# A change to a kernel

A Trainium2 kernel in raw Bass. Each change is traced through the code before it is run; then its result is given, and at the end why.

## The inputs

From the reference program:

~~~python
kernel_name = 'mk_xattn_seq_d1_seqx_r4_1e631f'
~~~

The reference program's inputs, by name, type and shape:

~~~text
x: float32 [32, 256, 256]
ctx_768: float32 [32, 256, 192]
L0_xattn_ln1_g: float32 [256]
L0_xattn_ln1_b: float32 [256]
L0_xattn_ln2_g: float32 [256]
L0_xattn_ln2_b: float32 [256]
L0_xattn_ln3_g: float32 [256]
L0_xattn_ln3_b: float32 [256]
L0_xattn_sa_wq: float32 [256, 1024]
L0_xattn_sa_wk: float32 [256, 1024]
L0_xattn_sa_wv: float32 [256, 1024]
L0_xattn_sa_wo: float32 [1024, 256]
L0_xattn_sa_bo: float32 [256]
L0_xattn_ca_wq: float32 [256, 1024]
L0_xattn_ca_wk: float32 [192, 1024]
L0_xattn_ca_wv: float32 [192, 1024]
L0_xattn_ca_wo: float32 [1024, 256]
L0_xattn_ca_bo: float32 [256]
L0_xattn_ff_w1: float32 [256, 2048]
L0_xattn_ff_b1: float32 [2048]
L0_xattn_ff_w2: float32 [1024, 256]
L0_xattn_ff_b2: float32 [256]
~~~

## The kernel

This version passes the check below. Parts that the changes do not touch are left out, as marked.

~~~python
from contextlib import ExitStack
from concourse import mybir
F32 = mybir.dt.float32
F32R = mybir.dt.float32r
ALU = mybir.AluOpType
ACT = mybir.ActivationFunctionType
AX_X = mybir.AxisListType.X
P = 128
D = 256
DK = D // P
S = 256
IT = S // P
H = 16
DH = 64
DA = H * DH
PAIRS = H // 2
HALF = PAIRS // 2
STEPS = PAIRS // 2
RING = 4
BLK = 32
NB = P // BLK
ROWS = 2 * IT
BANKS = 3
MOVES = 16 * NB * NB
STAGES = 4
EPS = 1e-5
SCALE = DH ** -0.5
DFF = 4 * D
FT = DFF // P
WCOLS = 2048
FILL, START, STEADY, LAST, DRAIN = ("nxt",), ("cur", "nxt"), ("prv", "cur", "nxt"), ("prv", "cur"), ("prv",)
LEFT, RIGHT = slice(0, DH), slice(DH, 2 * DH)
STEP_UNITS = (
    ((("v", 0, 0), "cur"), (("qk", 2), "cur"), (("qk", 3), "cur"), (("v", 0, 1), "cur")),
    ((("qk", 4), "cur"), (("qk", 5), "cur"), (("wo", 0), "prv")),
    ((("x",), "nxt"), (("v", 1, 0), "cur"), (("qk", 6), "cur"), (("qk", 7), "cur"), (("v", 1, 1), "cur")),
    ((("qk", 0), "nxt"), (("qk", 1), "nxt"), (("wo", 1), "prv")),
)
ORDER = [user for step in STEP_UNITS for user in step]
assert len(ORDER) % BANKS == 0 and len(STEP_UNITS) == STEPS
def bank_of(unit):
    return [u for u, _ in ORDER].index(unit) % BANKS
def user_before(t, unit, batches):
    place = [u for u, _ in ORDER].index(unit)
    if not isinstance(t, int):
        place -= BANKS
        u, part = ORDER[place]
        return u, batch_of(t - 1 if place < 0 else t, part)
    while t >= -1:
        place -= BANKS
        if place < 0:
            place, t = place + len(ORDER), t - 1
        u, part = ORDER[place]
        if t >= -1 and 0 <= batch_of(t, part) < batches:
            return u, batch_of(t, part)
    return None
def attended(t, n, parts):
    part, step = ("prv", n + 2) if n < 2 else ("cur", n - 2)
    return (batch_of(t, part), step) if part in parts else None
def batch_of(t, part):
    return t - 1 if part == "prv" else t if part == "cur" else t + 1
def at_least(eng, sem, value):
    if not (isinstance(value, int) and value <= 0):
        eng.wait_ge(sem, value)
def over_batches(eng, batches, iteration, unroll=1, first=1):
    iteration(-1, FILL, 1)
    iteration(0, START, 0)
    for t in range(1, first):
        iteration(t, STEADY, t % 2)
    with eng.Fori(first, batches - unroll, unroll) as t:
        for i in range(unroll):
            iteration(t + i if i else t, STEADY, (first + i) % 2)
    iteration(batches - 1, LAST, 1)
    iteration(batches, DRAIN, 0)
def block_kernel(nc, x, ctx, ln1_g, ln1_b, ln2_g, ln2_b, ln3_g, ln3_b, sa_wq, sa_wk, sa_wv, sa_wo, sa_bo,
                 ca_wq, ca_wk, ca_wv, ca_wo, ca_bo, ff_w1, ff_b1, ff_w2, ff_b2, out):
    B = x.shape[0]
    DC = ctx.shape[1]
    stack = ExitStack()
    with stack:
        def sb(name, shape, dt=F32):
            return stack.enter_context(nc.sbuf_tensor(name, shape, dt))
        def psum(name, shape):
            return stack.enter_context(nc.psum_tensor(name, shape, F32))
        def sem(name):
            return stack.enter_context(nc.semaphore(name))
        x_sa = nc.dram_tensor("x_sa_dram", (B, S, D), F32).ap()
        x_ca = nc.dram_tensor("x_ca_dram", (B, S, D), F32).ap()
        s_ps = psum("s_ps", [P, 2, 2, IT * S])
        unit_ps = psum("unit_ps", [P, BANKS, 2 * S])
# ... lines 91 to 94 left out
        ln_gain = sb("ln_gain", [P, 3, DK])
        ln_bias = sb("ln_bias", [P, 3, DK])
# ... lines 97 to 103 left out
        ctx_in = sb("ctx_in", [P, DK, S])
# ... lines 105 to 114 left out
        hT = sb("hT", [P, DK, S])
# ... lines 116 to 124 left out
        blocks = sb("blocks", [P, 2, 2, NB, IT * ROWS * BLK])
        pT = sb("pT", [P, 2, 2, NB, IT * ROWS * BLK])
# ... lines 127 to 130 left out
        PARAMS = 16 * 8
        const_ready = sem("const_ready")
        ident_zero = sem("ident_zero")
        norm_ld = sem("norm_ld")
        param_ld = sem("param_ld")
# ... lines 136 to 152 left out
        class AttentionPass(NormSemaphores):
            def __init__(self, name, norm, x_in, x_to, has_ctx, weights, w0, before):
                super().__init__(name)
                self.norm, self.x_in, self.x_to, self.weights, self.w0, self.before = norm, x_in, x_to, weights, w0, before
# ... lines 157 to 178 left out
                self.wo_done = sem(f"{name}_wo_done")
            def bank_free(self, eng, t, unit):
                user = user_before(t, unit, B)
                if user:
# ... lines 183 to 191 left out
        class FeedForwardPass(NormSemaphores):
            def __init__(self, name, norm, x_in):
                super().__init__(name)
                self.norm, self.x_in, self.has_ctx = norm, x_in, False
                self.h_done = sem(f"{name}_h_done")
                self.p_full = sem(f"{name}_p_full")
                self.gate_done = sem(f"{name}_gate_done")
                self.hid_done = sem(f"{name}_hid_done")
                self.u_hi = sem(f"{name}_u_hi")
                self.u_lo = sem(f"{name}_u_lo")
                self.w2_full = sem(f"{name}_w2_full")
                self.y_done = sem(f"{name}_y_done")
# ... lines 204 to 207 left out
        after = {sa: ca, ca: ff}
# ... lines 209 to 212 left out
        def w_pieces(n):
            w = staged[n][0]
            if w.shape[0] == P:
                return [(w, slice(0, P), slice(0, WCOLS))]
            if w.shape[0] == DC:
                last = slice(DA, 2 * DA)
                return [(w[0:P, :], slice(0, P), slice(0, DA)), (w[P:, :], LEFT, last), (w[P:, :], RIGHT, last)]
            return [(w.rearrange("(k p) n -> p k n", p=P), slice(0, P), slice(0, WCOLS))]
        def weights_after(ph):
            return range(ph.w0 + 4, min(ph.w0 + 8, len(staged)))
        def splits(ph, n, parts):
            place = {(START, 0): [2, 3]} if not ph.before else {(START, 0): [3]}
            return [ph.w0 + k for k in place.get((parts, n), [])]
        def splits_before(ph, n, parts):
            return [ph.w0, ph.w0 + 1] if (parts, n) == (FILL, STEPS - 1) and not ph.before else []
        def splits_after(ph, n, parts):
            return [weights_after(ph)[n]] if parts == DRAIN and n < 3 else []
        def next_norm(ph, t, parts):
            if parts == LAST and ph in after:
                return after[ph], 0
            return (ph, t + 1) if "nxt" in parts and not (parts == FILL and ph is not sa) else None
        def tiles(a):
            return a.rearrange("(i p) d -> p i d", p=P)
        def f32(a):
            return a.bitcast(F32)
        block = stack.enter_context(nc.Block())
        @block.sync
        def _(sp):
            def load_weight(n):
                if n >= STAGES:
                    sp.wait_ge(w_done, n - STAGES + 1)
                for w, rows, cols in w_pieces(n):
                    dst = w_stage[rows, n % STAGES, cols]
                    if len(w.shape) == 3:
                        dst = dst.rearrange("p (k n) -> p k n", k=w.shape[1])
                    sp.dma_start(dst, w).then_inc(stage_ld[n % STAGES], 16)
            def load_inputs(ph, b):
                at_least(sp, ph.ln_done, b)
                if ph is ff:
                    sp.wait_ge(ca.stored, 16 * (b + 1))
                sp.dma_start(x_ln[:], tiles(ph.x_in[b])).then_inc(ph.x_ld, 16)
            def load_context(ph, b):
                at_least(sp, ph.ctx_lo, 2 * b)
                sp.dma_start(ctx_in[:, 0, :], ctx[b, 0:P, :]).then_inc(ph.ctx_ld, 16)
                sp.dma_start(ctx_in[LEFT, 1, :], ctx[b, P:, :]).then_inc(ph.ctx_ld, 16)
                sp.dma_start(ctx_in[RIGHT, 1, :], ctx[b, P:, :]).then_inc(ph.ctx_ld, 16)
            def attention(ph):
                def move_blocks(b, n):
                    sp.wait_ge(ph.blocks_done, b * PAIRS + 2 * n + 2)
                    for i in range(NB):
                        for j in range(NB):
                            sp.dma_start(pT[j * BLK:(j + 1) * BLK, n % 2, :, i, :],
                                         blocks[i * BLK:(i + 1) * BLK, n % 2, :, j, :]).then_inc(ph.pt_ld[n % 2], 16)
                def iteration(t, parts, _parity):
                    if (norm := next_norm(ph, t, parts)) and norm[0].has_ctx:
                        load_context(*norm)
                    if parts == START:
                        for n in weights_after(ph):
                            load_weight(n)
                    for n in range(STEPS):
                        if n == 3 and "prv" in parts:
                            sp.wait_ge(ph.wo_done, 2 * t)
                            sp.dma_start(tiles(ph.x_to[t - 1]), x_out[:]).then_inc(ph.stored, 16)
                        if "cur" in parts:
                            move_blocks(t, n)
                            if n == 1:
                                at_least(sp, ph.xrb_done, t)
                                sp.dma_start(x_res[:], tiles(ph.x_in[t])).then_inc(ph.res_ld, 16)
                over_batches(sp, B, iteration, first=2)
            def load_norm(i, g, b, landed):
                sp.dma_start(ln_gain[:, i, :], g.rearrange("(k p) -> p k", p=P), allow_slow_non_contiguous=True).then_inc(landed, 16)
                sp.dma_start(ln_bias[:, i, :], b.rearrange("(k p) -> p k", p=P), allow_slow_non_contiguous=True).then_inc(landed, 16)
            load_inputs(sa, 0)
            load_norm(0, ln1_g, ln1_b, norm_ld)
# ... lines 287 to 290 left out
            sp.dma_start(b1_col[:], ff_b1.rearrange("(k p) -> p k", p=P),
                         allow_slow_non_contiguous=True).then_inc(param_ld, 16)
            for i, b in enumerate((sa_bo, ca_bo, ff_b2)):
                sp.dma_start(out_bias[:, i, :], b.unsqueeze(0).broadcast_to([P, D])).then_inc(param_ld, 16)
            for ph in passes:
                attention(ph)
            def iteration(t, parts, _parity):
                if "nxt" in parts and parts != FILL:
                    load_inputs(ff, t + 1)
                if "prv" in parts:
                    sp.wait_ge(ff.y_done, IT * t)
                    sp.dma_start(tiles(out[t - 1]), x_out[:]).then_inc(ff.stored, 16)
                    sp.wait_ge(ff.stored, 16 * t)
                if "cur" in parts:
                    at_least(sp, ff.xrb_done, t)
                    sp.dma_start(x_res[:], tiles(x_ca[t])).then_inc(ff.res_ld, 16)
            over_batches(sp, B, iteration, unroll=2)
            sp.wait_ge(ff.stored, 16 * B)
        @block.tensor
        def _(pe):
            def three(a_hi, a_lo, b_hi, b_lo):
                return [(a_hi, b_hi), (a_hi, b_lo), (a_lo, b_hi)]
            def product(dst, terms, start=True, stop=True):
                for n, (a, b) in enumerate(terms):
                    last = nc.tensor.matmul(dst, a, b, start=start and n == 0, stop=stop and n == len(terms) - 1)
                return last
            def attention(ph):
                def scores(t, m):
                    g = t * PAIRS + m
                    r = m % RING
                    if m % 2 == 0:
                        pe.wait_ge(ph.qk_lo, g + 2)
                    at_least(pe, ph.exp_done, g - 1)
                    for it in range(IT):
                        rows = slice(it * P, (it + 1) * P)
                        for n, (q, k) in enumerate(((qk_hi, qk_hi), (qk_hi, qk_lo), (qk_lo, qk_hi))):
                            for hd, part in enumerate((LEFT, RIGHT)):
                                last = nc.tensor.matmul(s_ps[:, m % 2, hd, it * S:(it + 1) * S], q[part, r, 0, rows],
                                                        k[part, r, 1, :], start=n == 0, stop=n == 2)
                    last.then_inc(ph.s_full, 1)
                def attend(b, n):
                    pe.wait_ge(ph.pt_ld[n % 2], MOVES * (2 * b + n // 2 + 1))
                    pe.wait_ge(ph.v_done, 4 * b + (2 if n < STEPS // 2 else 4))
                    at_least(pe, ph.a_lo_done, b * STEPS + n)
                    for i in range(2):
                        p = pT[:, n % 2, i, :, :].rearrange("p a (j h i c) -> p j h i a c", j=IT, h=2, i=IT)
                        for jt in range(IT):
                            for hd, part in enumerate((LEFT, RIGHT)):
                                last = nc.tensor.matmul(o_ps[part, i, :], v_f[:, jt, 2 * (2 * n + i) + hd, :], p[:, jt, hd],
                                                        start=jt == 0, stop=jt == IT - 1)
                    last.then_inc(ph.o_full, 1)
                def projection(slot, cols, side, tokens):
                    terms = []
                    for k in range(DK):
                        w = slice(k * DA + cols.start, k * DA + cols.stop)
                        if side == 1 and k == DK - 1:
                            terms += [(w_hi[:, slot, w], hT_hi[:, side, k, tokens]), (w_lo[:, slot, w], hT_hi[:, side, k, tokens])]
                        else:
                            terms += three(w_hi[:, slot, w], w_lo[:, slot, w], hT_hi[:, side, k, tokens], hT_lo[:, side, k, tokens])
                    return terms
                def run_unit(t, parts, unit, part):
                    b = batch_of(t, part)
                    bank = unit_ps[:, bank_of(unit), :]
                    ph.bank_free(pe, t, unit)
                    if unit[0] == "qk":
                        m = unit[1]
                        if m == 0:
                            if parts == FILL:
                                pe.wait_ge(w_done, ph.w0 + 2)
                            pe.wait_ge(ph.x_lo, b + 1)
                            if ph.has_ctx:
                                pe.wait_ge(ph.ctx_lo, 2 * (b + 1))
                        cols = slice(m * P, (m + 1) * P)
                        product(bank[:, 0:S], projection(0, cols, 0, slice(0, S)))
                        product(bank[:, S:2 * S], projection(1, cols, ph.kv, slice(0, S))).then_inc(ph.qk_full, 1)
                    elif unit[0] == "v":
                        _, c, jt = unit
                        if parts == START and (c, jt) == (0, 0):
                            pe.wait_ge(w_done, ph.w0 + 3)
                        rows = slice(jt * P, (jt + 1) * P)
                        cols = slice(c * HALF * P, (c + 1) * HALF * P)
                        product(bank, [(h, w) for w, h in projection(2, cols, ph.kv, rows)]).then_inc(ph.v_full, 1)
                    elif unit[0] == "wo":
                        half = unit[1]
                        pe.wait_ge(ph.a_lo_done, b * STEPS + 2 * half + 2)
                        for it in range(IT):
                            rows = slice(it * P, (it + 1) * P)
                            last = product(bank[:, it * D:(it + 1) * D],
                                           [term for m in range(half * HALF, (half + 1) * HALF)
                                            for term in three(a_hi[:, m, rows], a_lo[:, m, rows], w_hi[:, 3, m * D:(m + 1) * D],
                                                              w_lo[:, 3, m * D:(m + 1) * D])])
                        last.then_inc(ph.wo_full, 1)
                    else:
                        pe.wait_ge(ph.ln_done, b + 1)
                        for k in range(DK):
                            for it in range(IT):
                                last = nc.tensor.transpose(bank[:, k * S + it * P:k * S + (it + 1) * P],
                                                           x_n[:, it, k * P:(k + 1) * P], ident[:])
                        last.then_inc(ph.x_full, 1)
                def iteration(t, parts, _parity):
                    if parts == FILL and ph.before:
                        pe.wait_ge(ph.before.wo_done, 2 * B)
                    for n in range(STEPS):
                        if "cur" in parts:
                            scores(t, 2 * n)
                            scores(t, 2 * n + 1)
                        if behind := attended(t, n, parts):
                            attend(*behind)
                        for unit, part in STEP_UNITS[n]:
                            if part in parts:
                                run_unit(t, parts, unit, part)
                    if parts == START:
                        pe.wait_ge(w_done, ph.w0 + 4)
                over_batches(pe, B, iteration, first=2)
            pe.wait_ge(const_ready, 4)
            for ph in passes:
                attention(ph)
            def hidden(t, m, parity):
                g = t * FT + m
                if m == 0:
                    pe.wait_ge(ff.x_lo, t + 1)
                at_least(pe, ff.hid_done, g - 3)
                for half in range(2):
                    cols = slice(half * DFF + m * P, half * DFF + (m + 1) * P)
                    last = product(s_ps[:, m % 4 // 2, m % 2, half * S:(half + 1) * S],
                                   [term for k in range(DK) for term in three(w_hi[:, k, cols], w_lo[:, k, cols],
                                                                              hT_hi[:, parity, k, :], hT_lo[:, parity, k, :])])
                last.then_inc(ff.p_full, 1)
            def down(b, m):
                pe.wait_ge(ff.u_lo, b * FT + m + 1)
                if m == 0:
                    at_least(pe, ff.y_done, IT * b)
                for it, bank in enumerate((unit_ps[:, 0, :], unit_ps[:, 1, :])):
                    rows = slice(it * P, (it + 1) * P)
                    last = product(bank[:, 0:D], three(a_hi[:, m, rows], a_lo[:, m, rows],
                                                       w_hi[:, 2, m * D:(m + 1) * D], w_lo[:, 2, m * D:(m + 1) * D]),
                                   start=m == 0, stop=m == FT - 1)
                    if m == FT - 1:
                        last.then_inc(ff.w2_full, 1)
            def iteration(t, parts, parity):
                if parts == FILL:
                    pe.wait_ge(ca.wo_done, 2 * B)
                if parts == START:
                    pe.wait_ge(w_done, len(staged) - 1)
                for m in range(FT):
                    if "cur" in parts:
                        hidden(t, m, parity)
                    if m == FT - 4 and "nxt" in parts:
                        pe.wait_ge(ff.ln_done, t + 2)
                        at_least(pe, ff.h_done, t + 1)
                        for k in range(DK):
                            for it in range(IT):
                                last = nc.tensor.transpose(unit_ps[:, 2, k * S + it * P:k * S + (it + 1) * P],
                                                           x_n[:, it, k * P:(k + 1) * P], ident[:])
                        last.then_inc(ff.x_full, 1)
                    if m < 2 and "prv" in parts:
                        down(t - 1, m + FT - 2)
                    if m == 2 and parts == START:
                        pe.wait_ge(w_done, len(staged))
                    if m >= 2 and "cur" in parts:
                        down(t, m - 2)
            over_batches(pe, B, iteration, unroll=2)
        @block.scalar
        def _(act):
            def split_weight(n):
                act.wait_ge(stage_ld[n % STAGES], 16 * sum(len(w_pieces(k)) for k in range(n % STAGES, n + 1, STAGES)))
                _, scale, slot = staged[n]
                nc.scalar.activation(w_hi[:, slot, :], w_stage[:, n % STAGES, :], ACT.Copy, scale=scale).then_inc(w_hi_done, 1)
            def load_rows(ph, b):
                at_least(act, ph.ln_done, b)
                if ph is not sa:
                    act.wait_ge((sa if ph is ca else ca).stored, 16 * (b + 1))
                act.dma_start(x_ln[:], tiles(ph.x_in[b])).then_inc(ph.x_ld, 16)
            def normalise(ph, b):
                act.wait_ge(ph.x_ld, 16 * (b + 1))
                act.wait_ge(ph.rstd_ready, b + 1)
                at_least(act, ph.x_full, b)
                for it in range(IT):
                    op = nc.scalar.activation(x_n[:, it, :], x_ln[:, it, :], ACT.Identity, bias=ln_shift[:, it:it + 1],
                                              scale=rstd[:, it:it + 1])
                op.then_inc(ph.ln_done, 1)
            def attention(ph):
                def exponentials(t, m):
                    act.wait_ge(ph.max_done, t * PAIRS + m + 1)
                    at_least(act, ph.blocks_done, t * PAIRS + m - 1)
                    for r in range(ROWS):
                        op = nc.scalar.activation(probs[:, m % 2, r, :], s_ps[:, m % 2, r // IT, r % IT * S:(r % IT + 1) * S],
                                                  ACT.Exp, bias=neg_max[:, m % RING, r:r + 1],
                                                  accum_out=row_sum[:, m % RING, r:r + 1])
                    op.then_inc(ph.exp_done, 1)
                def attended_hi(b, n):
                    act.wait_ge(ph.o_full, b * STEPS + n + 1)
                    if n % 2 == 0:
                        at_least(act, ph.wo_full, 2 * b - 2 + n // 2 + 1)
                    nc.scalar.copy(a_hi[:, 2 * n:2 * n + 2, :], o_ps[:]).then_inc(ph.a_hi_done, 1)
                def scale_shift(b):
                    act.wait_ge(ph.x_full, b + 1)
                    at_least(act, ph.x_lo, b)
                    bank = unit_ps[:, bank_of(("x",)), :]
                    for k in range(DK):
                        op = nc.scalar.activation(hT[:, k, :], bank[:, k * S:(k + 1) * S], ACT.Identity,
                                                  bias=ln_bias[:, ph.norm, k:k + 1], scale=ln_gain[:, ph.norm, k:k + 1])
                    op.then_inc(ph.h_done, 1)
                def split_inputs(b):
                    at_least(act, ph.v_full, 4 * b)
                    act.wait_ge(ph.h_done, b + 1)
                    nc.scalar.copy(hT_hi[:, 0, :, :], hT[:]).then_inc(ph.x_hi, 1)
                    if ph.has_ctx:
                        act.wait_ge(ph.ctx_ld, 48 * (b + 1))
                        at_least(act, ph.ctx_lo, 2 * b)
                        nc.scalar.copy(hT_hi[:, 1, :, :], ctx_in[:]).then_inc(ph.ctx_hi, 1)
                def split_unit(t, unit, part):
                    b = batch_of(t, part)
                    bank = unit_ps[:, bank_of(unit), :]
                    if unit[0] == "qk":
                        act.wait_ge(ph.qk_full, b * PAIRS + unit[1] + 1)
                        nc.scalar.copy(qk_hi[:, unit[1] % RING, :, :],
                                       bank.rearrange("p (a s) -> p a s", a=2)).then_inc(ph.qk_hi, 1)
                    elif unit[0] == "v":
                        _, c, jt = unit
                        act.wait_ge(ph.v_full, 4 * b + 2 * c + jt + 1)
                        at_least(act, ph.o_full, b * STEPS - 2 + 2 * c)
                        nc.scalar.copy(v_f[:, jt, c * PAIRS:(c + 1) * PAIRS, :],
                                       bank.rearrange("p (h d) -> p h d", d=DH)).then_inc(ph.v_done, 1)
                def iteration(t, parts, _parity):
                    norm = next_norm(ph, t, parts)
                    if norm and parts != FILL:
                        if norm[0] is not ph:
                            act.wait_ge(ph.ln_done, B)
                        load_rows(*norm)
                    if parts == FILL and not ph.before:
                        act.wait_ge(norm_ld, 16 * 2)
                    if parts == START and not ph.before:
                        act.wait_ge(param_ld, PARAMS)
                    for n in range(STEPS):
                        for k in splits_before(ph, n, parts):
                            split_weight(k)
                        if n == 2 and norm:
                            normalise(*norm)
                        if n == 3 and "nxt" in parts:
                            split_inputs(t + 1)
                        if "cur" in parts:
                            exponentials(t, 2 * n)
                        for k in splits(ph, n, parts):
                            split_weight(k)
                        if behind := attended(t, n, parts):
                            attended_hi(*behind)
                        if n == 2 and "nxt" in parts:
                            scale_shift(t + 1)
                        if "cur" in parts:
                            exponentials(t, 2 * n + 1)
                        for unit, part in STEP_UNITS[n]:
                            if part in parts:
                                split_unit(t, unit, part)
                        for k in splits_after(ph, n, parts):
                            if n == 0:
                                act.wait_ge(ph.v_full, 4 * B)
                            split_weight(k)
                over_batches(act, B, iteration, first=2)
            for ph in passes:
                attention(ph)
            act.wait_ge(param_ld, PARAMS)
            def gelu(t, m):
                g = t * FT + m
                act.wait_ge(ff.p_full, g + 1)
                at_least(act, ff.hid_done, g - 1)
                nc.scalar.activation(gate[:, m % 2, :], s_ps[:, m % 4 // 2, m % 2, S:2 * S], ACT.Gelu,
                                     bias=b1_col[:, FT + m:FT + m + 1]).then_inc(ff.gate_done, 1)
            def hidden_hi(t, m):
                act.wait_ge(ff.hid_done, t * FT + m + 1)
                nc.scalar.copy(a_hi[:, m, :], hid[:, m % 2, :]).then_inc(ff.u_hi, 1)
            def iteration(t, parts, parity):
                for m in range(FT):
                    if "cur" in parts:
                        gelu(t, m)
                        if m:
                            hidden_hi(t, m - 1)
                        if m == FT - 1:
                            hidden_hi(t, m)
                    if m == FT - 3 and "nxt" in parts:
                        act.wait_ge(ff.h_done, t + 2)
                        nc.scalar.copy(hT_hi[:, 1 - parity, :, :], hT[:]).then_inc(ff.x_hi, 1)
            over_batches(act, B, iteration, unroll=2)
        @block.vector
        def _(dve):
            def split_weight(n):
                dve.wait_ge(w_hi_done, n + 1)
                _, scale, slot = staged[n]
                nc.vector.scalar_tensor_tensor(w_lo[:, slot, :], w_stage[:, n % STAGES, :], scale, f32(w_hi[:, slot, :]),
                                               ALU.mult, ALU.subtract).then_inc(w_done, 1)
            def norm_statistics(ph, b):
                dve.wait_ge(ph.x_ld, 16 * (b + 1))
                for it in range(IT):
                    op = nc.vector.bn_stats(bn[:, it, :], x_ln[:, it, :])
                op.then_inc(ph.bn_done, 1)
            def norm_moments(ph, b):
                for it in range(IT):
                    op = nc.vector.bn_aggr(mean_var[:, it, :], bn[:, it, :])
                op.then_inc(ph.stats_done, 1)
            def normalise(ph, b):
                dve.wait_ge(ph.stats_done, b + 1)
                dve.wait_ge(ph.rstd_ready, b + 1)
                for it in range(IT):
                    op = nc.vector.tensor_scalar(x_n[:, it, :], x_ln[:, it, :], mean_var[:, it, 0:1], rstd[:, it:it + 1],
                                                 ALU.subtract, ALU.mult)
                op.then_inc(ph.ln_done, 1)
            def scale_shift(ph, k, src):
                return nc.vector.tensor_scalar(hT[:, k, :], src, ln_gain[:, ph.norm, k:k + 1], ln_bias[:, ph.norm, k:k + 1],
                                               ALU.mult, ALU.add)
            def attention(ph):
                def maxima(t, m):
                    dve.wait_ge(ph.s_full, t * PAIRS + m + 1)
                    nc.vector.tensor_reduce(neg_max[:, m % RING, :], s_ps[:, m % 2, :, :].rearrange("p h (i j) -> p (h i) j", j=S),
                                            AX_X, ALU.max, negate=True).then_inc(ph.max_done, 1)
                def invert_sums(t, m):
                    dve.wait_ge(ph.exp_done, t * PAIRS + m + 1)
                    nc.vector.reciprocal(row_inv[:, m % RING, :], row_sum[:, m % RING, :]).then_inc(ph.inv_done, 1)
                def transpose_blocks(t, m):
                    n = m // 2
                    dve.wait_ge(ph.norm_done, t * PAIRS + m + 1)
                    if m % 2 == 0:
                        at_least(dve, ph.pt_ld[n % 2], MOVES * (2 * t + n // 2))
                    nc.vector.transpose(blocks[:, n % 2, m % 2, :, :].rearrange("p b (j r c) -> p r j b c", j=IT, c=BLK),
                                        probs[:, m % 2, :, :].rearrange("p r (j b c) -> p r j b c", j=IT, c=BLK)
                                        ).then_inc(ph.blocks_done, 1)
                def attended_lo(b, n):
                    dve.wait_ge(ph.a_hi_done, b * STEPS + n + 1)
                    nc.vector.tensor_tensor(a_lo[:, 2 * n:2 * n + 2, :], o_ps[:], f32(a_hi[:, 2 * n:2 * n + 2, :]),
                                            ALU.subtract).then_inc(ph.a_lo_done, 1)
                def qk_remainders(b, m):
                    dve.wait_ge(ph.qk_hi, b * PAIRS + m + 1)
                    nc.vector.tensor_tensor(qk_lo[:, m % RING, :, :],
                                            unit_ps[:, bank_of(("qk", m)), :].rearrange("p (a s) -> p a s", a=2),
                                            f32(qk_hi[:, m % RING, :, :]), ALU.subtract).then_inc(ph.qk_lo, 1)
                def project_out(b, half):
                    dve.wait_ge(ph.wo_full, 2 * b + half + 1)
                    if half == 0:
                        dve.wait_ge(ph.xrb_done, b + 1)
                        at_least(dve, ph.stored, 16 * b)
                    else:
                        dve.wait_ge(ph.wo_done, 2 * b + 1)
                    other = x_out if half else x_rb
                    nc.vector.tensor_tensor(x_out[:], unit_ps[:, bank_of(("wo", half)), :].rearrange("p (i d) -> p i d", d=D),
                                            other[:], ALU.add).then_inc(ph.wo_done, 1)
                def iteration(t, parts, _parity):
                    norm = next_norm(ph, t, parts)
                    if parts == START and not ph.before:
                        dve.wait_ge(param_ld, PARAMS)
                    for n in range(STEPS):
                        pairs = [(batch_of(t, part), unit[1]) for unit, part in STEP_UNITS[n] if unit[0] == "qk" and part in parts]
                        for k in splits_before(ph, n, parts):
                            split_weight(k)
                        if n == 1 and norm:
                            dve.wait_ge(norm[0].bn_done, norm[1] + 1)
                        if "cur" in parts:
                            maxima(t, 2 * n)
                            maxima(t, 2 * n + 1)
                        if n == 1 and norm:
                            norm_moments(*norm)
                        if n == 2 and "prv" in parts:
                            project_out(t - 1, 0)
                        if "cur" in parts:
                            invert_sums(t, 2 * n)
                        if behind := attended(t, n, parts):
                            attended_lo(*behind)
                        if n == 0 and norm:
                            norm_statistics(*norm)
                        for k in splits(ph, n, parts):
                            split_weight(k)
                        if "cur" in parts:
                            invert_sums(t, 2 * n + 1)
                            transpose_blocks(t, 2 * n)
                        for pair in pairs:
                            qk_remainders(*pair)
                        if "cur" in parts:
                            transpose_blocks(t, 2 * n + 1)
                        if n == 3 and "prv" in parts:
                            project_out(t - 1, 1)
                        for k in splits_after(ph, n, parts):
                            split_weight(k)
                over_batches(dve, B, iteration, first=2)
            for ph in passes:
                attention(ph)
            def gated(t, m):
                g = t * FT + m
                dve.wait_ge(ff.gate_done, g + 1)
                at_least(dve, ff.u_lo, g - 1)
                nc.vector.scalar_tensor_tensor(hid[:, m % 2, :], s_ps[:, m % 4 // 2, m % 2, 0:S], b1_col[:, m:m + 1],
                                               gate[:, m % 2, :], ALU.add, ALU.mult).then_inc(ff.hid_done, 1)
            def iteration(t, parts, parity):
                for m in range(FT):
                    nxt = "nxt" in parts and parts != FILL
                    if m == 1 and nxt:
                        dve.wait_ge(ff.bn_done, t + 2)
                    if "cur" in parts:
                        gated(t, m)
                    if m == 0 and nxt:
                        norm_statistics(ff, t + 1)
                    if m == 1 and nxt:
                        norm_moments(ff, t + 1)
                    if m == 1 and "prv" in parts:
                        dve.wait_ge(ff.xrb_done, t)
                        for it, bank in enumerate((unit_ps[:, 0, :], unit_ps[:, 1, :])):
                            dve.wait_ge(ff.w2_full, IT * (t - 1) + it + 1)
                            nc.vector.tensor_tensor(x_out[:, it, :], bank[:, 0:D], x_rb[:, it, :], ALU.add).then_inc(ff.y_done, 1)
                    if m == 3 and nxt:
                        normalise(ff, t + 1)
                    if m == FT - 4 and "nxt" in parts:
                        dve.wait_ge(ff.x_full, t + 2)
                        for k in range(DK):
                            op = scale_shift(ff, k, unit_ps[:, 2, k * S:(k + 1) * S])
                        op.then_inc(ff.h_done, 1)
                    if m == FT - 2 and "nxt" in parts:
                        dve.wait_ge(ff.x_hi, t + 2)
                        nc.vector.tensor_tensor(hT_lo[:, 1 - parity, :, :], hT[:], f32(hT_hi[:, 1 - parity, :, :]),
                                                ALU.subtract).then_inc(ff.x_lo, 1)
            over_batches(dve, B, iteration, unroll=2)
        @block.gpsimd
        def _(pool):
# ... lines 710 to 717 left out
            def deviation(ph, b):
                pool.wait_ge(ph.stats_done, b + 1)
                nc.gpsimd.tensor_tensor(var_eps[:], mean_var[:, :, 1], eps[:], ALU.add).then_inc(ph.eps_done, 1)
                nc.gpsimd.tensor_tensor(neg_mean[:], zero[:], mean_var[:, :, 0], ALU.subtract).then_inc(ph.eps_done, 1)
                pool.wait_ge(ph.eps_done, 3 * b + 2)
                nc.gpsimd.tensor_tensor(rstd[:], var_eps[:], neg_half[:], ALU.pow).then_inc(ph.eps_done, 1)
                pool.wait_ge(ph.eps_done, 3 * b + 3)
                nc.gpsimd.tensor_tensor(ln_shift[:], neg_mean[:], rstd[:], ALU.mult).then_inc(ph.rstd_ready, 1)
            def residual(ph, b, bias):
                pool.wait_ge(ph.res_ld, 16 * (b + 1))
                if ph is not ff:
                    at_least(pool, ph.wo_done, 2 * b - 1)
                nc.gpsimd.tensor_tensor(x_rb[:], x_res[:], out_bias[:, bias:bias + 1, :].broadcast_to([P, IT, D]),
                                        ALU.add).then_inc(ph.xrb_done, 1)
            def attention(ph):
                def normalise(t, m):
                    pool.wait_ge(ph.inv_done, t * PAIRS + m + 1)
                    nc.gpsimd.tensor_tensor(probs[:, m % 2, :, :], probs[:, m % 2, :, :],
                                            row_inv[:, m % RING, :].unsqueeze(2).broadcast_to([P, ROWS, S]),
                                            ALU.mult).then_inc(ph.norm_done, 1)
                def remainders(b):
                    pool.wait_ge(ph.x_hi, b + 1)
                    nc.gpsimd.tensor_tensor(hT_lo[:, 0, :, :], hT[:], f32(hT_hi[:, 0, :, :]), ALU.subtract).then_inc(ph.x_lo, 1)
                    if ph.has_ctx:
                        pool.wait_ge(ph.ctx_hi, b + 1)
                        nc.gpsimd.tensor_tensor(hT_lo[:, 1, 0, :], ctx_in[:, 0, :], f32(hT_hi[:, 1, 0, :]),
                                                ALU.subtract).then_inc(ph.ctx_lo, 1)
                        pool.wait_ge(ph.ctx_lo, 2 * b + 1)
                        nc.gpsimd.tensor_tensor(hT_hi[RIGHT, 1, 1, :], ctx_in[RIGHT, 1, :], f32(hT_hi[RIGHT, 1, 1, :]),
                                                ALU.subtract).then_inc(ph.ctx_lo, 1)
                        pool.wait_ge(ph.ctx_lo, 2 * b + 2)
                def iteration(t, parts, _parity):
                    norm = next_norm(ph, t, parts)
                    if parts == START and not ph.before:
                        pool.wait_ge(param_ld, PARAMS)
                    for n in range(STEPS):
                        if "prv" in parts and n == 1:
                            residual(ph, t - 1, ph.norm)
                        if n == 3 and "nxt" in parts:
                            remainders(t + 1)
                        if n == 1 and norm:
                            deviation(*norm)
                        if "cur" in parts:
                            normalise(t, 2 * n)
                            normalise(t, 2 * n + 1)
                over_batches(pool, B, iteration, first=2)
            for ph in passes:
                attention(ph)
            def hidden_lo(t, m):
                pool.wait_ge(ff.u_hi, t * FT + m + 1)
                nc.gpsimd.tensor_tensor(a_lo[:, m, :], hid[:, m % 2, :], f32(a_hi[:, m, :]), ALU.subtract).then_inc(ff.u_lo, 1)
            def iteration(t, parts, parity):
                for m in range(FT):
                    if "cur" in parts:
                        hidden_lo(t, m)
                    if m == 5 and "cur" in parts:
                        residual(ff, t, 2)
                    if m == 1 and "nxt" in parts and parts != FILL:
                        deviation(ff, t + 1)
            over_batches(pool, B, iteration, unroll=2)
_INS = ["x", "ctx_768"] + ["L0_xattn_" + n for n in (
    "ln1_g ln1_b ln2_g ln2_b ln3_g ln3_b sa_wq sa_wk sa_wv sa_wo sa_bo ca_wq ca_wk ca_wv ca_wo ca_bo "
    "ff_w1 ff_b1 ff_w2 ff_b2").split()]
def kernel(**inputs):
    import numpy as _np
    import concourse.bacc as _bacc
    from concourse import mybir as _mybir
    from concourse.bass_utils import run_bass_kernel_spmd as _run
    nc = _bacc.Bacc("TRN2", target_bir_lowering=False, num_devices=1)
    arrays, args = {}, []
    for name in _INS:
        a = _np.asarray(inputs[name])
        a = _np.ascontiguousarray(a.transpose(0, 2, 1) if name == "ctx_768" else a)
        arrays[f"in_{name}_dram"] = a
        args.append(nc.dram_tensor(f"in_{name}_dram", a.shape, _mybir.dt.from_np(a.dtype), kind="ExternalInput").ap())
    shape = arrays["in_x_dram"].shape
    args.append(nc.dram_tensor("out_dram", shape, F32, kind="ExternalOutput").ap())
    block_kernel(nc, *args)
    r = _run(nc, [arrays], core_ids=[0])
    return r.results[0]["out_dram"]
~~~

## The check

Each version is built for the chip and then run in the instruction-level simulator with its race detector on. The run must end, and the outputs must be finite and agree with the reference within bounds. A version can fail by a data race, a semaphore race, a deadlock, NaN or inf, wrong values, a read of memory that it has not written, or a refusal by the build. The simulator fills memory that was never written with NaN and refuses most reads of bytes that still belong to an earlier tile. The race detector takes semaphore waits and drains, with what follows from them, as order. Queue order serves between TensorE's matmuls and transposes, except in the row-tile case below; on another engine it does not order a compute instruction's write after an earlier compute instruction's read, whatever the distance. It also counts as data races, when nothing orders them, two engines on one PSUM bank and 32-partition quadrant, reads included; two matmuls from different row tiles of one tiling mode into one bank and quadrant; and two Pool instructions in which different Q7 cores both read or both write the same 16 partitions, the cores being counted from each operand's start partition. A wait on an engine's compute instruction covers its earlier compute instructions. Most reads of SBUF or PSUM bytes last written under another tensor's name are refused, padding included.

## Change 1, to the kernel above

~~~diff
--- before.py
+++ after.py
@@ -22,6 +22,7 @@
 ROWS = 2 * IT
 BANKS = 3
 MOVES = 16 * NB * NB
+BY_ACT = 3
 STAGES = 4
 EPS = 1e-5
 SCALE = DH ** -0.5
@@ -33,7 +34,7 @@
 STEP_UNITS = (
     ((("v", 0, 0), "cur"), (("qk", 2), "cur"), (("qk", 3), "cur"), (("v", 0, 1), "cur")),
     ((("qk", 4), "cur"), (("qk", 5), "cur"), (("wo", 0), "prv")),
-    ((("x",), "nxt"), (("v", 1, 0), "cur"), (("qk", 6), "cur"), (("qk", 7), "cur"), (("v", 1, 1), "cur")),
+    ((("v", 1, 0), "cur"), (("x",), "nxt"), (("qk", 6), "cur"), (("qk", 7), "cur"), (("v", 1, 1), "cur")),
     ((("qk", 0), "nxt"), (("qk", 1), "nxt"), (("wo", 1), "prv")),
 )
 ORDER = [user for step in STEP_UNITS for user in step]
@@ -57,6 +58,14 @@
 def attended(t, n, parts):
     part, step = ("prv", n + 2) if n < 2 else ("cur", n - 2)
     return (batch_of(t, part), step) if part in parts else None
+def attended_before(t, n, parts):
+    if n:
+        return attended(t, n - 1, parts)
+    return (t - 1, 1) if "prv" in parts else None
+def moved(t, n, parts):
+    if n:
+        return (t, n - 1) if "cur" in parts else None
+    return (t - 1, STEPS - 1) if "prv" in parts else None
 def batch_of(t, part):
     return t - 1 if part == "prv" else t if part == "cur" else t + 1
 def at_least(eng, sem, value):
@@ -75,7 +84,7 @@
 def block_kernel(nc, x, ctx, ln1_g, ln1_b, ln2_g, ln2_b, ln3_g, ln3_b, sa_wq, sa_wk, sa_wv, sa_wo, sa_bo,
                  ca_wq, ca_wk, ca_wv, ca_wo, ca_bo, ff_w1, ff_b1, ff_w2, ff_b2, out):
     B = x.shape[0]
-    DC = ctx.shape[1]
+    DC = ca_wk.shape[0]
     stack = ExitStack()
     with stack:
         def sb(name, shape, dt=F32):
@@ -253,14 +262,16 @@
                 sp.dma_start(x_ln[:], tiles(ph.x_in[b])).then_inc(ph.x_ld, 16)
             def load_context(ph, b):
                 at_least(sp, ph.ctx_lo, 2 * b)
-                sp.dma_start(ctx_in[:, 0, :], ctx[b, 0:P, :]).then_inc(ph.ctx_ld, 16)
-                sp.dma_start(ctx_in[LEFT, 1, :], ctx[b, P:, :]).then_inc(ph.ctx_ld, 16)
-                sp.dma_start(ctx_in[RIGHT, 1, :], ctx[b, P:, :]).then_inc(ph.ctx_ld, 16)
+                sp.dma_start(ctx_in[:], ctx[b].rearrange("(k p) s -> p k s", p=P)).then_inc(ph.ctx_ld, 16)
             def attention(ph):
                 def move_blocks(b, n):
-                    sp.wait_ge(ph.blocks_done, b * PAIRS + 2 * n + 2)
+                    freed, ready = b * STEPS + n - 1, b * PAIRS + 2 * n + 2
+                    if not isinstance(b, int):
+                        freed, ready = sp.to_reg(freed), sp.to_reg(ready)
+                    at_least(sp, ph.o_full, freed)
+                    sp.wait_ge(ph.blocks_done, ready)
                     for i in range(NB):
-                        for j in range(NB):
+                        for j in range(NB - 1 if i < BY_ACT else NB):
                             sp.dma_start(pT[j * BLK:(j + 1) * BLK, n % 2, :, i, :],
                                          blocks[i * BLK:(i + 1) * BLK, n % 2, :, j, :]).then_inc(ph.pt_ld[n % 2], 16)
                 def iteration(t, parts, _parity):
@@ -394,11 +405,11 @@
                         if "cur" in parts:
                             scores(t, 2 * n)
                             scores(t, 2 * n + 1)
-                        if behind := attended(t, n, parts):
-                            attend(*behind)
                         for unit, part in STEP_UNITS[n]:
                             if part in parts:
                                 run_unit(t, parts, unit, part)
+                        if behind := attended(t, n, parts):
+                            attend(*behind)
                     if parts == START:
                         pe.wait_ge(w_done, ph.w0 + 4)
                 over_batches(pe, B, iteration, first=2)
@@ -483,22 +494,23 @@
                     if n % 2 == 0:
                         at_least(act, ph.wo_full, 2 * b - 2 + n // 2 + 1)
                     nc.scalar.copy(a_hi[:, 2 * n:2 * n + 2, :], o_ps[:]).then_inc(ph.a_hi_done, 1)
-                def scale_shift(b):
-                    act.wait_ge(ph.x_full, b + 1)
-                    at_least(act, ph.x_lo, b)
-                    bank = unit_ps[:, bank_of(("x",)), :]
-                    for k in range(DK):
-                        op = nc.scalar.activation(hT[:, k, :], bank[:, k * S:(k + 1) * S], ACT.Identity,
-                                                  bias=ln_bias[:, ph.norm, k:k + 1], scale=ln_gain[:, ph.norm, k:k + 1])
-                    op.then_inc(ph.h_done, 1)
+                def move_blocks(b, n):
+                    act.wait_ge(ph.blocks_done, b * PAIRS + 2 * n + 2)
+                    at_least(act, ph.o_full, b * STEPS + n - 1)
+                    for i in range(BY_ACT):
+                        j = NB - 1
+                        act.dma_start(pT[j * BLK:(j + 1) * BLK, n % 2, :, i, :],
+                                      blocks[i * BLK:(i + 1) * BLK, n % 2, :, j, :]).then_inc(ph.pt_ld[n % 2], 16)
                 def split_inputs(b):
                     at_least(act, ph.v_full, 4 * b)
                     act.wait_ge(ph.h_done, b + 1)
                     nc.scalar.copy(hT_hi[:, 0, :, :], hT[:]).then_inc(ph.x_hi, 1)
                     if ph.has_ctx:
-                        act.wait_ge(ph.ctx_ld, 48 * (b + 1))
+                        act.wait_ge(ph.ctx_ld, 16 * (b + 1))
                         at_least(act, ph.ctx_lo, 2 * b)
                         nc.scalar.copy(hT_hi[:, 1, :, :], ctx_in[:]).then_inc(ph.ctx_hi, 1)
+                def evacuated_early(n):
+                    return [unit for unit in STEP_UNITS[n] if unit[0][0] in ("qk", "v")][:2 if n % 2 == 0 else 1]
                 def split_unit(t, unit, part):
                     b = batch_of(t, part)
                     bank = unit_ps[:, bank_of(unit), :]
@@ -518,30 +530,32 @@
                         if norm[0] is not ph:
                             act.wait_ge(ph.ln_done, B)
                         load_rows(*norm)
-                    if parts == FILL and not ph.before:
-                        act.wait_ge(norm_ld, 16 * 2)
-                    if parts == START and not ph.before:
-                        act.wait_ge(param_ld, PARAMS)
                     for n in range(STEPS):
+                        units = [unit for unit in STEP_UNITS[n] if unit[1] in parts]
                         for k in splits_before(ph, n, parts):
                             split_weight(k)
-                        if n == 2 and norm:
-                            normalise(*norm)
-                        if n == 3 and "nxt" in parts:
-                            split_inputs(t + 1)
+                        if behind := attended_before(t, n, parts):
+                            attended_hi(*behind)
+                        if ready := moved(t, n, parts):
+                            move_blocks(*ready)
                         if "cur" in parts:
                             exponentials(t, 2 * n)
                         for k in splits(ph, n, parts):
                             split_weight(k)
-                        if behind := attended(t, n, parts):
-                            attended_hi(*behind)
-                        if n == 2 and "nxt" in parts:
-                            scale_shift(t + 1)
+                        if n == 3 and parts == FILL:
+                            split_inputs(t + 1)
+                        for unit in units:
+                            if unit in evacuated_early(n):
+                                split_unit(t, *unit)
                         if "cur" in parts:
                             exponentials(t, 2 * n + 1)
-                        for unit, part in STEP_UNITS[n]:
-                            if part in parts:
-                                split_unit(t, unit, part)
+                        for unit in units:
+                            if unit not in evacuated_early(n):
+                                split_unit(t, *unit)
+                        if n == 1 and norm:
+                            normalise(*norm)
+                        if n == 2 and "nxt" in parts and parts != FILL:
+                            split_inputs(t + 1)
                         for k in splits_after(ph, n, parts):
                             if n == 0:
                                 act.wait_ge(ph.v_full, 4 * B)
@@ -622,6 +636,12 @@
                     nc.vector.tensor_tensor(qk_lo[:, m % RING, :, :],
                                             unit_ps[:, bank_of(("qk", m)), :].rearrange("p (a s) -> p a s", a=2),
                                             f32(qk_hi[:, m % RING, :, :]), ALU.subtract).then_inc(ph.qk_lo, 1)
+                def scale_inputs(b):
+                    dve.wait_ge(ph.x_full, b + 1)
+                    at_least(dve, ph.x_lo, b)
+                    for k in range(DK):
+                        op = scale_shift(ph, k, unit_ps[:, bank_of(("x",)), k * S:(k + 1) * S])
+                    op.then_inc(ph.h_done, 1)
                 def project_out(b, half):
                     dve.wait_ge(ph.wo_full, 2 * b + half + 1)
                     if half == 0:
@@ -634,6 +654,8 @@
                                             other[:], ALU.add).then_inc(ph.wo_done, 1)
                 def iteration(t, parts, _parity):
                     norm = next_norm(ph, t, parts)
+                    if parts == FILL and not ph.before:
+                        dve.wait_ge(norm_ld, 16 * 2)
                     if parts == START and not ph.before:
                         dve.wait_ge(param_ld, PARAMS)
                     for n in range(STEPS):
@@ -647,20 +669,24 @@
                             maxima(t, 2 * n + 1)
                         if n == 1 and norm:
                             norm_moments(*norm)
+                        if behind := attended_before(t, n, parts):
+                            attended_lo(*behind)
+                        if n == 2 and "nxt" in parts:
+                            scale_inputs(t + 1)
                         if n == 2 and "prv" in parts:
                             project_out(t - 1, 0)
-                        if "cur" in parts:
-                            invert_sums(t, 2 * n)
-                        if behind := attended(t, n, parts):
-                            attended_lo(*behind)
                         if n == 0 and norm:
                             norm_statistics(*norm)
                         for k in splits(ph, n, parts):
                             split_weight(k)
                         if "cur" in parts:
+                            invert_sums(t, 2 * n)
+                        for pair in pairs[:1]:
+                            qk_remainders(*pair)
+                        if "cur" in parts:
                             invert_sums(t, 2 * n + 1)
                             transpose_blocks(t, 2 * n)
-                        for pair in pairs:
+                        for pair in pairs[1:]:
                             qk_remainders(*pair)
                         if "cur" in parts:
                             transpose_blocks(t, 2 * n + 1)
@@ -753,13 +779,13 @@
                     for n in range(STEPS):
                         if "prv" in parts and n == 1:
                             residual(ph, t - 1, ph.norm)
-                        if n == 3 and "nxt" in parts:
-                            remainders(t + 1)
                         if n == 1 and norm:
                             deviation(*norm)
                         if "cur" in parts:
                             normalise(t, 2 * n)
                             normalise(t, 2 * n + 1)
+                        if n == 2 and "nxt" in parts:
+                            remainders(t + 1)
                 over_batches(pool, B, iteration, first=2)
             for ph in passes:
                 attention(ph)
@@ -787,7 +813,10 @@
     arrays, args = {}, []
     for name in _INS:
         a = _np.asarray(inputs[name])
-        a = _np.ascontiguousarray(a.transpose(0, 2, 1) if name == "ctx_768" else a)
+        if name == "ctx_768":
+            a = a.transpose(0, 2, 1)
+            a = _np.concatenate([a, a[:, P:]], axis=1)
+        a = _np.ascontiguousarray(a)
         arrays[f"in_{name}_dram"] = a
         args.append(nc.dram_tensor(f"in_{name}_dram", a.shape, _mybir.dt.from_np(a.dtype), kind="ExternalInput").ap())
     shape = arrays["in_x_dram"].shape
~~~

### Trace

1. Hunks in order:
   - `BY_ACT = 3` is added, and `x` moves behind `v,1,0` in `STEP_UNITS`, so banks change.
   - `attended_before` and `moved` are added; `DC` comes from `ca_wk`.
   - The context load is one DMA (`ctx_ld` 48→16), with the host concatenating rows.
   - SP `move_blocks` gains an `o_full` wait and leaves three blocks to ACT (`pT`, `blocks`, `pt_ld`).
   - PE runs `attend` after the units.
   - ACT drops `scale_shift` and its `norm_ld`/`param_ld` waits, and reorders evacuations and `split_inputs`.
   - DVE gains `scale_inputs` (`hT`, `h_done`) and the `norm_ld` wait, and moves `attended_lo` and `qk_remainders`.
   - Pool runs `remainders` at the end of step 2.

2. Banks. The new ORDER is v00, qk2, qk3, v01, qk4, qk5, wo0, v10, x, qk6, qk7, v11, qk0, qk1, wo1: 15 entries, 15 % 3 = 0. `v10` takes bank 1 after qk4, `x` bank 2 after qk5, qk6 bank 0 after wo0, qk7 bank 1 after v10, v11 bank 2 after x. At t=0, qk3 walks back through wo1 (batch -2) and v11 (batch -1) to x (batch 0), which exists. At t=2, qk3's earlier user is wo1 of batch 0. `bank_free` is partly left out; it takes its user from `user_before`, and `h_done` is still incremented once per batch, after the bank is read.

3. Context. `LEFT` rows of `P:` imply 192 rows; concatenating `a[:, P:]` gives 256. `"(k p) s -> p k s"` puts rows 128–191 in partitions 0–63 of k=1 and the copy in 64–127, the same bytes as before. `DC` must stay 192 for `w_pieces`, and `ca_wk.shape[0]` keeps it. One DMA adds 16 and ACT waits `16 * (b + 1)`. The next load waits `ctx_lo` 2b, after the Pool reads, which follow ACT's.

4. Counting `pt_ld`. SP: i=0..2 gives 3 each, i=3 gives 4, so 13. ACT: i=0..2 with j=3, so 3. Together 16 × 16 = 256 = `MOVES`, and every (i, j) is moved once.

5. Can increments from the next group on the same semaphore meet an earlier wait? Group (b,n+2) waits `o_full` ≥ 4b+n+1 on both queues, which is attend (b,n) complete, and that attend already waited for the full count. For (0,0) and (0,1) the thresholds are -1 and 0, so they are skipped; (0,2) waits 1; (1,0) waits 3, attend (0,2). The DVE wait `MOVES * (2 * t + n // 2)` precedes the transpose whose `blocks_done` gates the next group. Thus no stray increment can meet either wait, and `pT` is not rewritten under an attend. As the Trainium skill's DMA page warns, intermediate counts tell nothing about which bytes landed; only full totals are used here.

6. ACT's share: `moved` gives (t,n-1) at step n, and (t-1,3) at step 0. START step 0 gives None; DRAIN step 0 gives (B-1,3); later DRAIN steps give None. All four groups per batch move once. `attended_before` gives (t-1,1), (t-1,2), (t-1,3), (t,0) at steps 0..3. START starts with (0,0) at step 3, and DRAIN ends with (B-1,3) at step 2. Each attend is evacuated once, on both ACT and DVE.

7. Does a cycle arise? Steady step 2 is the densest.
   - PE: scores 4,5; v10 (bank from qk4, DVE step 1); x needs `ln_done` t+2, from ACT at the end of step 1; qk6 needs wo0 read; qk7; v11 needs `h_done`; then attend (t,0).
   - DVE: maxima 4,5, then attended_lo (t-1,3) from ACT's step start, then scale_inputs (needs only x), then project_out (t-1,0), freeing qk6's bank.
   - ACT: attended_hi, move (t,1) (blocks from DVE step 1, `o_full` 4t from PE step 1), exp 4, v10, qk6, exp 5, qk7, v11, split_inputs.
   - Pool: normalise 4,5, then remainders, after split_inputs; normalise 6,7 follow.

   Each wait points to something earlier in this order. ACT's normalise at step 1 needs Pool's deviation, which precedes normalise 2,3 and needs DVE's moments right after maxima.

8. Step 0: ACT needs attend (t-1,1), which PE issued in step 3 of t-1, and `blocks_done` 8t from DVE's step 3. PE attend (t-1,2) needs ACT's blocks from its step 3. SP move (t,0) waits 4t-1, that same attend. DVE transpose (t,2) waits group (t-1,3), which ACT issues at step 0. No backward edge appears.

9. wo0 of t-1 at step 1 needs `a_lo_done` 4(t-1)+2: attended_lo (t-1,1) runs at DVE step 0. wo1 needs 4(t-1)+4: (t-1,3) runs at DVE step 2. Rewriting `a_hi` slots 0..3 by (t,0) waits `wo_full` 2t-1, which wo0 of t-1 reaches.

10. `v_f`: v00 of t waits `o_full` 4t-2, attend (t-1,1), read in the preceding step; the later attends (t-1,2) and (t-1,3) read heads 8–15 only. v10 waits 4t, attend (t-1,3), issued at the end of PE step 1. The delayed `attend` still precedes every unit that needs it.

11. `hT` has a new writer. Previous readers are the ACT copy and Pool `remainders`; `scale_inputs` waits `x_lo` ≥ b, after Pool, which itself waited `x_hi`. `split_inputs(t + 1)` waits `v_full` 4(t+1): PE has then run qk6, qk7 and v11, the last readers of `hT_hi`. Between passes, ca's `x_full` comes after PE's `sa.wo_done` 2B wait, and PE's first qk unit had waited `x_lo`.

12. Removed waits. `ln_gain`/`ln_bias` were read by ACT; now DVE reads them and waits `norm_ld` 32 in FILL of sa, then `param_ld` in START. ACT reads `b1_col` only after its own `act.wait_ge(param_ld, PARAMS)` ahead of the feed-forward part.

13. FILL and START. In sa FILL, ACT splits weights 0 and 1 at n==3 before `split_inputs`, DVE finishes them at the same step, and PE qk0 waits 2. Pool's FILL `remainders` waits `x_hi` with nothing needed behind it. START: ACT exp 0, splits 2 and 3, then v00; DVE splits before invert_sums; PE v00 waits 3. These meet. In LAST, ACT normalise (ca,0) has rows loaded at the start, with `sa.stored` 16 already reached.

14. Operands: DVE `tensor_scalar` from PSUM to fp32 SBUF with two [P,1] fp32 scalars is allowed by the VectorE page. ACT-issued DMAs between SBUF tensors are plain HWDGE copies. `sp.to_reg` values are used in the waits that directly follow.

15. `evacuated_early` and its complement cover each unit once: step 0 v00, qk2; step 1 qk4; step 2 v10, qk6; step 3 qk0. DVE's `pairs[:1]` are qk2, qk4, qk6, qk0, matching ACT's early ones. qk slots: qk4 overwrites slot 0 after scores 0 on PE's queue, proved by `qk_full`.

16. Weighing: nothing traced fails. The riskiest access is the ACT-queue writing of `pT` on the shared `pt_ld`, closed by `at_least(act, ph.o_full, b * STEPS + n - 1)` and its SP twin. The residual risk lies in the left-out part of `bank_free` and in the register use of `to_reg`. The forecast is a pass.

Verdict before the run: it passes the check (chance of passing: 82 in 100).

### Result

The version passed the check. It also gave the right result on a Trainium2 chip.

## Why change 1 passed

A near version deadlocked:

~~~text
DeadlockException: Deadlock detected!
simulate(): machine quiescent with 46 timeline(s) still parked — deadlock:
  core 0 I-1263: parked on SemWait { wait: SyncWait { sync_type: semaphore, id: 143, ant_name: Some("sa_wo_done"), wait_mode: sem_ge_imm, wait_value: Some(1), wait_reg: None }, receive_overhead_ns: 29 }
  core 0 I-1281: parked on Devic
~~~

From that version to this one:

~~~diff
--- before.py
+++ after.py
@@ -674,4 +674,6 @@
                         if n == 2 and "nxt" in parts:
                             scale_inputs(t + 1)
+                        if n == 2 and "prv" in parts:
+                            project_out(t - 1, 0)
                         if n == 0 and norm:
                             norm_statistics(*norm)
@@ -682,6 +684,4 @@
                         for pair in pairs[:1]:
                             qk_remainders(*pair)
-                        if n == 2 and "prv" in parts:
-                            project_out(t - 1, 0)
                         if "cur" in parts:
                             invert_sums(t, 2 * n + 1)
~~~

The easiest place to break is DVE step 2, where `project_out(t - 1, 0)` must run before the remainder of `qk6`. In `ORDER`, `wo0` has index 6 and `qk6` index 9, so both use bank 0 and `qk6` follows `wo0` of batch t-1. The body of `bank_free` is partly left out, but it takes its user from `user_before`. The bank is freed by `project_out`, which increments `wo_done`.

In this version the line `if n == 2 and "prv" in parts:` stands before `for pair in pairs[:1]:`, so the bank is read out before DVE waits for `qk_hi`. The original kernel also had it before its `for pair in pairs:` loop.

The near version put it after `qk_remainders(*pair)`. At step 2 DVE then waits for `qk_hi` of `qk6`, ACT waits for `qk_full`, PE waits for bank 0, and only the `project_out` queued behind the DVE wait would free it. At t=1 the needed value is 2·0+1 = 1, which matches the message's `sa_wo_done` with value 1. The message does not name the engine; the parked instruction is likely PE's. The rule comes from the code: an engine runs its stream in order, so a wait cannot depend on a line behind it.

The trace in hindsight. The forecast was right. Step 7 decided it: it puts `project_out (t-1, 0)` on DVE as "freeing qk6's bank", and step 2 gives the banks. Step 7 is false in "scale_inputs (needs only x)": it also waits `at_least(dve, ph.x_lo, b)`, as step 11 says. Step 9 is false in "slots 0..3 by (t,0)": with n=0 the copy writes slots 0 and 1, and (t,1) writes 2 and 3 behind the same wait. Neither alters the outcome. Step 2 rested on the left-out part of `bank_free`. The pass settles the `to_reg` doubt and the `bank_free` doubt for the simulator, and the chip run gave the right result.

To carry over. When evacuations are reordered on an engine that also frees a PSUM bank, check that the read freeing the bank stands ahead of any wait on the bank's next user.
